# A change to a kernel

A Trainium2 kernel in raw Bass. Each change is traced through the code before it is run; then its result is given, and at the end why.

## The inputs

From the reference program:

~~~python
kernel_name = 'mk_gnn_resnorm_d4_gnn_r16_1344f4'
~~~

The reference program's inputs, by name, type and shape:

~~~text
x: float32 [3125, 128]
src: int32 [53125]
dst: int32 [53125]
edge_attr_32: float32 [53125, 32]
edge_attr_32_n2: float32 [53125, 32]
edge_type_16: int32 [53125]
edge_type_8: int32 [53125]
L0_gnn_W1: float32 [4, 128, 128]
L0_gnn_b1: float32 [4, 128]
L0_gnn_W2: float32 [4, 128, 128]
L0_gnn_b2: float32 [4, 128]
L1_gnn_W: float32 [8, 128, 128]
L1_gnn_root: float32 [128, 128]
L1_gnn_bias: float32 [128]
L2_gnn_weight: float32 [8, 128, 128]
L2_gnn_comp: float32 [16, 8]
L2_gnn_attn_w1: float32 [320, 128]
L2_gnn_attn_b1: float32 [128]
L2_gnn_attn_w2: float32 [128, 1]
L2_gnn_attn_b2: float32 [1]
L2_gnn_update: float32 [128, 128]
L3_gnn_W: float32 [8, 128, 128]
L3_gnn_bias_term: float32 [8, 128]
L3_gnn_gate_weight: float32 [8, 128, 1]
L3_gnn_gate_bias: float32 [8, 1]
L3_gnn_loop_weight: float32 [128, 128]
~~~

## The kernel

This version passes the check below. Parts that the changes do not touch are left out, as marked.

~~~python
import concourse.bass as bass
from concourse import mybir
from contextlib import ExitStack
F32 = mybir.dt.float32
BF16 = mybir.dt.bfloat16
I32 = mybir.dt.int32
I16 = mybir.dt.int16
ALU = mybir.AluOpType
ACT = mybir.ActivationFunctionType
AXX = mybir.AxisListType.X
P = 128
N = 3125
E = 53125
D = 128
DE = 32
BLOCKS = -(-N // P)
NP = BLOCKS * P
LASTN = N - (BLOCKS - 1) * P
TILES = -(-E // P)
STEPS = TILES + BLOCKS - 1
TQ, TC = 104, 4
LAYERS = 4
F = 16
SMALL = 13
TW = TC * P
R1, R2, R3, BASES = 8, 16, 8, 8
EPS = 1e-5
G, NB = 6, 3
# ... lines 29 to 33 left out
WAITS, PLACES, WROW = SPT, SPT + 6, 2 * SPT + 8
# ... lines 35 to 37 left out
AHEAD_T = 3
RING, RW = AHEAD_T * TPT, D + 16
CHUNKS = (TURNS - 1) * len(SIZES) + 2
# ... lines 41 to 49 stand in the diff
FG, FNB = 5, 5
FIT = -(-(TILES + FBLOCKS - 1) // (FG * FNB))
FSTEPS = FIT * FG * FNB
# ... lines 53 to 62 left out
PARTS3 = 3
KB = 512
CH = -(-NA // KB)
# ... lines 66 to 70 left out
EARLY_SETS, SETW = 3, 9
# ... lines 72 to 77 left out
FULLQ, ENDQ = E // TW, E % TW
EVENQ = FULLQ // 16 * 16
# ... lines 80 to 106 left out
def gnn(nc, x, src, dst, ea1, ea2, et16, et8, g0w1, g0b1, g0w2, g0b2, g1w, g1root, g1bias,
        g2w, g2comp, g2aw1, g2ab1, g2aw2, g2ab2, g2upd, g3w, g3bias, g3gw, g3gb, g3loop, out):
    with ExitStack() as ctx:
# ... lines 110 to 114 left out
        def sem(name):
            return ctx.enter_context(nc.semaphore(name))
# ... lines 117 to 124 left out
        adj = sb("adj", [P, BLOCKS, NA], BF16)
        big = adj[:, :, :].rearrange("p h n -> p (h n)").bitcast(F32)
        used = [0]
        def carve(shape, dt=F32):
            w = 1
            for k in shape[1:]:
                w *= k
            words = -(-w // 2) if dt == BF16 else w
            assert used[0] + words <= BLOCKS * NA // 2
            a = big[0:shape[0], used[0]:used[0] + words]
            used[0] += words
            if dt != F32:
                a = a.bitcast(dt)
            if len(shape) == 3:
                a = a.rearrange("p (a b) -> p a b", a=shape[1])
            elif len(shape) == 4:
                a = a.rearrange("p (a b c) -> p a b c", a=shape[1], b=shape[2])
            return a
# ... lines 143 to 148 stand in the diff
        key1 = carve([P, TILES], BF16)
# ... lines 150 to 155 stand in the diff
        LOWB = -(-used[0] * 2 // NA)
        assert LOWB < 10
# ... lines 158 to 160 left out
        ring = carve([P, RING, RW])
# ... lines 162 to 178 left out
        carry = carve([TQ, 4 * R1])
        carryT = carve([R1, 4 * TQ])
        before8 = carve([R1, 2, TQ + 1])
        added = carve([TQ, 2 * R1])
        total_at = used[0]
# ... lines 184 to 198 stand in the diff
        y1 = carve([P, D])
        bst1 = carve([P, 6])
# ... lines 201 to 208 left out
        used[0] = 0
# ... lines 210 to 247 left out
        feat = sb("feat", [P, NP + PARTS3 * NP // 2])
        hT = feat[:, 0:NP]
        yb = hT[:, 0:SETW * D].rearrange("p (q f) -> p q f", q=SETW)
        idx8 = hT[:, SETW * D:SETW * D + TILES].bitcast(I32)
        o0 = SETW * D + TILES
        bst = hT[:, o0:o0 + 6 * SETW].rearrange("p (q w) -> p q w", q=SETW)
        bag = hT[:, o0 + 6 * SETW:o0 + 8 * SETW].rearrange("p (q w) -> p q w", q=SETW)
        std, rstd = hT[:, o0 + 8 * SETW:o0 + 9 * SETW], hT[:, o0 + 9 * SETW:o0 + 10 * SETW]
        xTb = hT[:, o0 + 10 * SETW:o0 + 10 * SETW + 4 * D].rearrange("p (s f) -> p s f", s=4)
# ... lines 257 to 272 stand in the diff
        foh = feat[:, 0:o1].bitcast(BF16).rearrange("p (g j k) -> p g j k", g=FNB, j=FG)
        flo = feat[:, o1:o2].bitcast(BF16).rearrange("p (g n j) -> p g n j", g=FNB, j=FG)
        col_io = feat[:, o2:o3].bitcast(I16)
        fkey = feat[:, o3:o3 + FW]
        check_out = feat[0:1, o3 + FW:o3 + FW + CHECKW]
# ... lines 278 to 294 left out
        tile8 = sb("tile8", [P, TILES], I16)
# ... lines 296 to 315 left out
        ident = sb("ident", [P, P])
# ... lines 317 to 321 left out
        misc = ps("misc", [P, KB])
# ... lines 323 to 325 left out
        pads_set = sem("pads_set")
# ... lines 327 to 364 left out
        near_pads = sem("near_pads")
        near_in = sem("near_in")
        counting = sem("counting")
        carry_ready = sem("carry_ready")
        carry_ps = sem("carry_ps")
        added_ready = sem("added_ready")
        added_ps = sem("added_ps")
# ... lines 372 to 377 stand in the diff
        hot_ready = sem("hot_ready")
        nodes_set = sem("nodes_set")
# ... lines 380 to 392 left out
        x3_ready = sem("x3_ready")
        sum_ready = sem("sum_ready")
        low_free = sem("low_free")
# ... lines 396 to 408 left out
        gmsgs_in = [sem(f"gmsgs_in{c}") for c in range(NB)]
# ... lines 410 to 513 left out
        def _(sp):
# ... lines 515 to 518 left out
            for k, a in ((1, src), (2, et8), (3, et16)):
                sp.dma_start(ids_i[0:EVENQ, k, :], a[0:EVENQ * TW].rearrange("(q e) -> q e", q=EVENQ)).then_inc(ids_in, 16)
            sp.dma_start(later_i[0:EVENQ, :],
                         dst[COUNT_MAX:COUNT_MAX + EVENQ * TW].rearrange("(q e) -> q e", q=EVENQ)).then_inc(ids_in, 16)
            sp.wait_ge(pads_set, 3)
            for k, a in ((1, src), (2, et8), (3, et16)):
                sp.dma_start(ids_i[EVENQ:FULLQ, k, :], a[EVENQ * TW:FULLQ * TW].rearrange("(q e) -> q e", e=TW)).then_inc(ids_in, 16)
                sp.dma_start(ids_i[FULLQ:TQ, k, 0:ENDQ], a[FULLQ * TW:E].rearrange("(q e) -> q e", q=1)).then_inc(ids_in, 16)
            sp.dma_start(later_i[EVENQ:FULLQ, :],
                         dst[COUNT_MAX + EVENQ * TW:COUNT_MAX + FULLQ * TW].rearrange("(q e) -> q e", e=TW)).then_inc(ids_in, 16)
            sp.dma_start(later_i[FULLQ:TQ, 0:ENDQ - COUNT_MAX],
                         dst[COUNT_MAX + FULLQ * TW:E].rearrange("(q e) -> q e", q=1)).then_inc(ids_in, 16)
            def every_tile(at_, n):
                return bass.AP(dst.tensor, dst.offset + at_, [[TILES * P, 1], [P, n]])
            sp.dma_start(firsts_i, every_tile(0, TILES)).then_inc(ends_in, 16)
            sp.dma_start(lasts_i[:, 0:TILES - 1], every_tile(P - 1, TILES - 1)).then_inc(ends_in, 16)
            sp.dma_start(lasts_i[:, TILES - 1:TILES], every_tile(E - 1, 1)).then_inc(ends_in, 16)
# ... lines 536 to 547 left out
            sp.dma_start(unc[0:LASTN, (CH - 1) % 2, 0, :], x[(BLOCKS - 1) * P:N]).then_inc(xc_in[(CH - 1) % 2], 16)
            hold(sp, peak_set, 1)
            peak_sp = load_peak(mybir.EngineType.SP)
            sp.sem_inc(slice_out, 1)
# ... lines 552 to 554 left out
            def layers(general):
                for l in range(LAYERS):
# ... lines 557 to 564 stand in the diff
                        sp.dma_start(wrel[:, :, z * SL:(z + 1) * SL].rearrange("r d o -> d r o"), sl_out).then_inc(slice_out, 16)
                    if l < LAYERS - 2:
                        sp.wait_ge(prep_ready, 2 * l + 2)
                        matrices(l + 1)
                    elif l == LAYERS - 2:
                        sp.wait_ge(un_ready, made(l, CH))
                        sp.dma_start(wmat, g0w2[l + 1:l + 2].rearrange("l d o -> (l d) o")).then_inc(wmat_in, 16)
                        sp.dma_start(wrow, g0b2[l + 1:l + 2].rearrange("l d -> (l d)").partition_broadcast(P)).then_inc(wmat_in, 16)
            sp.wait_ge(xt_ps, CH - 1)
            matrices(0)
            with sp.If(peak_sp > 0):
# ... lines 576 to 582 stand in the diff
                sp.dma_start(o[0:EVENQ, :], a[0:EVENQ * TW].rearrange("(q e) -> q e", q=EVENQ)).then_inc(lists_in, 16)
                sp.dma_start(o[EVENQ:FULLQ, :], a[EVENQ * TW:FULLQ * TW].rearrange("(q e) -> q e", e=TW)).then_inc(lists_in, 16)
                sp.dma_start(o[FULLQ:TQ, 0:ENDQ], a[FULLQ * TW:E].rearrange("(q e) -> q e", q=1)).then_inc(lists_in, 16)
# ... lines 586 to 589 left out
            sp.dma_start(tab1[:, 0:R1 * D].rearrange("p (r o) -> p r o", r=R1), g1w.rearrange("r d o -> d r o")).then_inc(tab_in, 16)
            sp.dma_start(tab1[:, R1 * D:(R1 + 1) * D], g1root).then_inc(tab_in, 16)
            sp.dma_start(rows[:, 0, :], g1bias.partition_broadcast(P)).then_inc(tab_in, 16)
            def normalized_rows(b, n):
                sp.wait_ge(xnorm_set, b + n)
# ... lines 595 to 610 stand in the diff
            sp.wait_ge(sum_ready, 2 * LAYERS)
            for o, a in ((rows[:, 1, :], g2ab1.partition_broadcast(P)),
# ... lines 613 to 625 left out
            sp.wait_ge(slice_out, SLICES * 16 + 1)
# ... lines 627 to 629 left out
            with sp.If(peak_sp > 0):
                for b in range(BLOCKS):
                    sp.wait_ge(gprod_free, 2 * b + 2)
                    sp.dma_start(rows1[b * P:(b + 1) * P], stage[:, b % SLOTS, 0:R1 * D]).then_inc(grows_out[b % SLOTS], 16)
            sp.dma_start(tab[:, 0:R3 * D].rearrange("p (r o) -> p r o", r=R3), g3w.rearrange("r d o -> d r o")).then_inc(tab3_in, 16)
            sp.dma_start(tab[:, R3 * D:(R3 + 1) * D], g3loop).then_inc(tab3_in, 16)
            for s in range(3):
                sp.sem_inc(table0_set[s], 1)
                sp.sem_inc(out_done[s], 1)
# ... lines 639 to 675 left out
        def _(pool):
# ... lines 677 to 795 left out
            def released(ph):
                for r in range(AHEAD_T):
                    for c in range(len(SIZES)):
                        for _ in range(TURNS // 3 + (1 if r == 0 and c < 2 else 0)):
                            pool.sem_inc(msgs_in[r][c], 16 * SIZES[c])
# ... lines 801 to 809 left out
            def of_pairs():
                for n in range(2):
                    pool.indirect_dma_start(xe[:, n, :], None, table0,
# ... lines 813 to 827 stand in the diff
                        for s in range(3):
                            pool.wait_ge(table0_set[s], USES2[s] * 16 + 1)
                        pool.wait_ge(small_in, SMALL * 16)
                    if general:
                        if ph == 2:
                            of_pairs()
                        if weight is not None:
                            pool.wait_ge(weights_set, ph)
                        general_gathers(LAYERS - 1 + ph, idx, table, weight)
                        pool.wait_ge(ggroup_free, (LAYERS + ph) * GROUPS + NB)
# ... lines 838 to 856 left out
        def _(pe):
            pe.sem_inc(fstep_done, AHEAD)
            pe.sem_inc(xTb_ready, 2)
# ... lines 860 to 948 left out
            def general_sums(z, nodes_first, degrees):
                def body(t):
                    sizes = groups_of(t)
                    blk = load_row(t, 0, sum(sizes), (BLOCKS - 1) * P)
                    for c, n in enumerate(sizes):
# ... lines 954 to 956 left out
                        for j in range(n):
                            at_ = blk[c * sizes[0] + j]
# ... lines 959 to 984 left out
            def layer_rows(l, c):
                pe.wait_ge(rT_ready, l * CH + c + 1)
# ... lines 987 to 994 left out
            def turn_matrix(l):
                pe.wait_ge(w_in, 32 * (l + 1))
                pe.wait_ge(un_ready, made(l, 0))
                nc.tensor.transpose(misc[:, 0:D], w2l, ident[:, :]).then_inc(prep_ps, 1)
            def join_matrices(l):
                pe.wait_ge(prep_ready, 2 * l + 1)
                nc.tensor.matmul(misc[:, D:2 * D], w2T, w1l, start=True, stop=True)
                nc.tensor.matmul(misc[:, 2 * D:3 * D], b2b, w1l, start=True, stop=True).then_inc(prep_ps, 1)
            def general_layers():
# ... lines 1004 to 1007 left out
                for l in range(LAYERS):
# ... lines 1009 to 1014 left out
                    for b in range(BLOCKS):
                        nc.tensor.matmul(acc[:, b * P:(b + 1) * P], un[:, b, :], ident[:, :],
                                         start=False, stop=True, skip_group_check=True)
                    general_sums(l, False, False)
# ... lines 1019 to 1025 stand in the diff
                def block_sums(l, chunks, b, begin):
                    pe.wait_ge(x3_ready, b + (l * BLOCKS + 1))
                    for s in range(PARTS3):
                        for c in chunks:
                            last = nc.tensor.matmul(acc[:, c * KB:c * KB + chunk(c)], x3[:, s, bass.ds(b, 1), :].rearrange("p b f -> p (b f)"),
                                                    adj[:, bass.ds(b, 1), c * KB:c * KB + chunk(c)].rearrange("p b n -> p (b n)"),
                                                    start=(begin and s == 0), stop=True, skip_group_check=True)
                    return last
                def early(l, a, b):
                    if a == 0:
                        block_sums(l, range(0, 4), 0, True)
                    with pe.Fori(max(a, 1), b) as k:
                        block_sums(l, range(0, 4), k, False)
                def late(l, a, b):
                    if a == 0:
                        block_sums(l, range(4, CH), 0, True)
                    with pe.Fori(max(a, 1), b) as k:
                        block_sums(l, range(4, CH), k, False)
                for l in range(LAYERS):
                    if l == 0:
# ... lines 1046 to 1056 left out
                        early(l, 14, 18)
                        x_rows(5)
                        x_columns(6)
# ... lines 1060 to 1079 stand in the diff
                    if l < LAYERS - 1:
                        for c in range(4):
                            late(l, 4 * c, 4 * c + 4)
# ... lines 1083 to 1094 stand in the diff
                            last = nc.tensor.transpose(misc[:, c * TQ:(c + 1) * TQ], key_b[:, c * P:(c + 1) * P], ident[0:TQ, 0:TQ])
                        last.then_inc(key_ps, 1)
                        late(l, 16, BLOCKS - 1)
                    block_sums(l, range(4, CH), BLOCKS - 1, False).then_inc(sum_ready, 1)
                for c in range(4, CH):
# ... lines 1100 to 1105 stand in the diff
                o = acc[:, (b % 4) * KB:(b % 4) * KB + D]
                nc.tensor.matmul(o, xTb[:, b % 4, :], tab1[:, R1 * D:(R1 + 1) * D], start=True, stop=False)
                nc.tensor.matmul(o, ones[0:1, :], rows[0:1, 0, :], start=False, stop=True).then_inc(root_full, 1)
# ... lines 1109 to 1112 left out
            def turned_rows(general):
                for b in range(BLOCKS):
# ... lines 1115 to 1117 left out
                    nc.tensor.transpose(acc[:, o:o + P], xn[:, b, :], ident[:, :]).then_inc(tp_full, 1)
# ... lines 1119 to 1128 left out
            def transposed(ph, b):
# ... lines 1130 to 1134 left out
                nc.tensor.transpose(turned_at(ph, b), xo[:, b.r, :], ident[:, :]).then_inc(xT_ps, 1)
# ... lines 1136 to 1220 left out
            def sums(ph, t):
                sizes = groups_of(t)
                width = D + 1 if ph == 2 else D
# ... lines 1224 to 1231 left out
                place = load_row(t, PLACES, sum(sizes), (RING - 1) * RW)
# ... lines 1233 to 1254 left out
            def one_pass(ph, general):
# ... lines 1256 to 1268 left out
                if general:
# ... lines 1270 to 1274 left out
                    for _ in range(GROUPS1 if ph == 1 else GROUPS):
                        pe.sem_inc(group_free, 1)
# ... lines 1277 to 1284 left out
            def edge_weights():
                pe.wait_ge(carry_ready, 1)
                for n in range(4):
                    last = nc.tensor.transpose(misc[0:R1, n * TQ:(n + 1) * TQ], carry[:, n * R1:(n + 1) * R1], ident[0:TQ, 0:TQ])
                last.then_inc(carry_ps, 1)
                pe.wait_ge(added_ready, 1)
                for n in range(2):
                    last = nc.tensor.transpose(misc[0:TQ, n * R1:(n + 1) * R1], before8[:, n, n:n + TQ], ident[0:R1, 0:R1])
                last.then_inc(added_ps, 1)
                pe.wait_ge(weights_ready, 1)
                for c in range(TC):
                    last = nc.tensor.transpose(misc[:, c * TQ:(c + 1) * TQ], total[:, 0, c * P:(c + 1) * P], ident[0:TQ, 0:TQ])
                last.then_inc(weights_ps, 1)
                pe.wait_ge(weights_set, 1)
            def pair_weights():
# ... lines 1300 to 1305 left out
                nc.tensor.matmul(misc[0:F, 0:D], xeT[:, F:2 * F], wattn[:, 1, :], start=False, stop=False)
                nc.tensor.matmul(misc[0:F, 0:D], feT[:, :], wattn[0:HALF, 2, :], start=False, stop=True).then_inc(h_ps_full, 1)
                pe.wait_ge(alpha_ready, 2)
                nc.tensor.matmul(misc[:, 0:F], alphab[:, :], ident[0:F, 0:F], start=True, stop=True).then_inc(h_ps_full, 1)
# ... lines 1310 to 1316 stand in the diff
                else:
                    first_pass()
# ... lines 1319 to 1335 left out
        def _(act):
            nc.scalar.preload_act_table(ACT.Copy)
            act.wait_ge(iota_set, 7)
            for t, by in zip(idents, SCALES):
                nc.scalar.activation(t[:, :], ident[0:TQ, 0:TQ], ACT.Copy, scale=float(by)).then_inc(idents_set, 1)
# ... lines 1341 to 1344 left out
            for k, by in enumerate((3, RING)):
                nc.scalar.activation(turn_f[0:1, k, :], turn_i[0:1, k, :], ACT.Copy, scale=-float(by)).then_inc(places_set, 1)
            for n, t in enumerate((tile8, tile16)):
                act.wait_ge(tiles_ps, n + 1)
                nc.scalar.activation(t[:, :].rearrange("p (q c) -> p c q", c=TC),
                                     misc[:, 0:TILES].rearrange("p (c q) -> p c q", c=TC), ACT.Copy).then_inc(tiles_set, 1)
# ... lines 1351 to 1534 left out
        def _(dve):
# ... lines 1536 to 1663 left out
            def split_chunk(l, c, u):
# ... lines 1665 to 1676 left out
                nc.vector.engine_nop().then_inc(x3_ready, nb)
# ... lines 1678 to 1687 left out
            def general_hots(z):
                dve.wait_ge(ggroup_free, z * GROUPS + NB)
                def body(t):
                    sizes = groups_of(t)
                    for c, n in enumerate(sizes):
                        dve.wait_ge(ggroup_free, z * GROUPS + t.num(NB, c + 1))
                        one_hot(hot[:, c, 0:n, :], node_iob[:, :], t.num(SPT, c * sizes[0]), n).then_inc(ghot_ready, 1)
                turns(dve, body)
            def merge(l):
# ... lines 1697 to 1701 left out
                nc.vector.tensor_copy(l0c[:, 0:2 * D], misc[:, D:3 * D]).then_inc(prep_ready, 1)
                dve.wait_ge(prep_ready, 2 * l + 2)
            keying = [0]
            def key_link(ins):
                keying[0] += 1
# ... lines 1707 to 1713 stand in the diff
                dve.wait_ge(firsts_in, 16)
                key_link(nc.vector.tensor_single_scalar(firsts, firsts, 4, ALU.arith_shift_right))
                nc.vector.tensor_single_scalar(walk1[:, :, 0], firsts, FB - 1, ALU.bitwise_and)
# ... lines 1717 to 1722 stand in the diff
                key_link(nc.vector.tensor_single_scalar(et_l, dst_l, FB - 1, ALU.bitwise_and))
                key_link(nc.vector.tensor_copy(key_a, et_l))
                key_link(nc.vector.scalar_tensor_tensor(key_b, key_b, float(FB), key_a, ALU.mult, ALU.add))
                key_link(nc.vector.tensor_single_scalar(dst_l, dst_l, 4, ALU.arith_shift_right))
                key_link(nc.vector.tensor_copy(key_a, dst_l))
# ... lines 1728 to 1733 stand in the diff
                                      misc[:, 0:TILES].rearrange("p (c q) -> p c q", c=TC)).then_inc(key1_set, 1)
            def updates(l, general):
                last = l == LAYERS - 1
                if last:
                    dve.wait_ge(wmat_in, 48)
                for c in range(CH):
# ... lines 1740 to 1745 left out
                    nc.vector.tensor_tensor(o, own[0:n_, 0:nb * D].rearrange("p (b f) -> p b f", f=D),
                                            wrow[0:n_, :].unsqueeze(1).to_broadcast([n_, nb, D]), ALU.add).then_inc(un_ready, 1)
# ... lines 1748 to 1757 left out
            def join_parts(l):
# ... lines 1759 to 1762 left out
                dve.sem_inc(joined, 1)
                general_hots(l)
                hold(dve, gtable_set, l * 16 + 16)
            def layers(general):
                for l in range(LAYERS):
                    if l < LAYERS - 1:
                        merge(l)
# ... lines 1770 to 1775 stand in the diff
            def norm(i):
                b, n_ = SETS[i]
                nc.vector.tensor_tensor(yb[:, 0:n_, :], un[:, b:b + n_, :], xn[:, b:b + n_, :], ALU.add).then_inc(chain, 1)
                hold(dve, chain, i * CPS + 1)
                for q in range(n_):
                    ins = nc.vector.bn_stats(bst[:, q, :], yb[:, q, :])
                ins.then_inc(chain, 1)
                hold(dve, chain, i * CPS + 2)
                for q in range(n_):
                    ins = nc.vector.bn_aggr(bag[:, q, :], bst[:, q, :])
                ins.then_inc(bag_ready, 1)
                dve.wait_ge(std_ready, i + 1)
                nc.vector.reciprocal(rstd[:, 0:n_], std[:, 0:n_]).then_inc(chain, 1)
                hold(dve, chain, i * CPS + 3)
                for q in range(n_):
                    nc.vector.tensor_scalar(xn[:, b + q, :], yb[:, q, :], bag[:, q, 0:1], rstd[:, q:q + 1],
                                            ALU.subtract, ALU.mult).then_inc(xnorm_set, 1)
# ... lines 1793 to 1803 left out
            def kind_hots(t, c):
                j = PARTS_AT[c]
                for i, n_ in enumerate(PIECES[c]):
                    k = 2 * c + i
                    at_ = t.num(NP1, k - HOTS1)
# ... lines 1809 to 1852 left out
            def block_sum(ph, t, b, general):
# ... lines 1854 to 1863 left out
                else:
                    c = 1 if t is None else 0
                    at_ = At(BLOCKS // 3, 0) if t is None else t
# ... lines 1867 to 1955 left out
            def counted(ins):
                n_count[0] += 1
                ins.then_inc(counting, 1)
                dve.wait_ge(counting, n_count[0])
# ... lines 1960 to 1967 stand in the diff
                    nc.vector.tensor_single_scalar(of_kind[:, r, :], kinds, float(r), ALU.is_equal)
                nc.vector.tensor_tensor(edge_k[:, 2:3], near[:, 1:2], near[:, TW:TW + 1], ALU.is_equal)
# ... lines 1970 to 1982 left out
                nc.vector.tensor_scalar(carry[:, 3 * R1:4 * R1], bwd[:, :, 0], edge_k[:, 0:1], None, ALU.mult).then_inc(carry_ready, 1)
                counted(nc.vector.memset(before8[:, :, :], 0.0))
                dve.wait_ge(carry_ps, 1)
                counted(nc.vector.tensor_copy(carryT[:, :], misc[0:R1, 0:4 * TQ]))
                nc.vector.tensor_tensor_scan(before8[:, 0, 1:TQ + 1], carryT[:, 0:TQ], carryT[:, TQ:2 * TQ], 0.0, ALU.mult, ALU.add)
                nc.vector.tensor_tensor_scan(before8[:, 1, 0:TQ][:, ::-1], carryT[:, 2 * TQ:3 * TQ][:, ::-1], carryT[:, 3 * TQ:4 * TQ][:, ::-1],
                                             0.0, ALU.mult, ALU.add).then_inc(added_ready, 1)
# ... lines 1990 to 1995 left out
                dve.wait_ge(added_ps, 1)
# ... lines 1997 to 2007 left out
                nc.vector.reciprocal(own, own).then_inc(weights_ready, 1)
                dve.wait_ge(weights_ps, 1)
                nc.vector.tensor_copy(w1[:, :].rearrange("p (q c) -> p c q", c=TC),
                                      misc[:, 0:TILES].rearrange("p (c q) -> p c q", c=TC)).then_inc(weights_set, 1)
# ... lines 2012 to 2020 left out
            def pair_weights():
# ... lines 2022 to 2031 left out
                for r in range(R2):
                    if r == 0:
                        counted(nc.vector.tensor_scalar(w2[:, :], rel16[:, :], float(r), alphar[:, r:r + 1], ALU.is_equal, ALU.mult))
                    else:
                        counted(nc.vector.tensor_scalar(w1[:, :], rel16[:, :], float(r), alphar[:, r:r + 1], ALU.is_equal, ALU.mult))
                        counted(nc.vector.tensor_tensor(w2[:, :], w2[:, :], w1[:, :], ALU.add))
                nc.vector.engine_nop().then_inc(weights_set, 1)
# ... lines 2039 to 2048 stand in the diff
                    dve.wait_ge(prod_free[1], BLOCKS)
                    dve.wait_ge(prod_free[3], BLOCKS)
# ... lines 2051 to 2057 left out
            with dve.If(peak_dve > 0):
                nc.vector.tensor_copy(idx0[:, :], tile8[:, :]).then_inc(counting, 1)
                dve.wait_ge(counting, 1)
                nc.vector.tensor_single_scalar(idx0[:, :], idx0[:, :], 3, ALU.arith_shift_right).then_inc(idx0_set, 1)
# ... lines 2062 to 2093 left out
~~~

## The check

Each version is built for the chip and then run in the instruction-level simulator with its race detector on. The run must end, and the outputs must be finite and agree with the reference within bounds. A version can fail by a data race, a semaphore race, a deadlock, NaN or inf, wrong values, a read of memory that it has not written, or a refusal by the build. The simulator fills memory that was never written with NaN and refuses most reads of bytes that still belong to an earlier tile. The race detector takes semaphore waits and drains, with what follows from them, as order. Queue order serves between TensorE's matmuls and transposes, except in the row-tile case below; on another engine it does not order a compute instruction's write after an earlier compute instruction's read, whatever the distance. It also counts as data races, when nothing orders them, two engines on one PSUM bank and 32-partition quadrant, reads included; two matmuls from different row tiles of one tiling mode into one bank and quadrant; and two Pool instructions in which different Q7 cores both read or both write the same 16 partitions, the cores being counted from each operand's start partition. A wait on an engine's compute instruction covers its earlier compute instructions. Most reads of SBUF or PSUM bytes last written under another tensor's name are refused, padding included.

## Change 1, to the kernel above

~~~diff
--- before.py
+++ after.py
@@ -41,9 +41,11 @@
 FIRST = AHEAD_T * len(SIZES)
 BANK3 = 3
 NODES_BANK = 6
+KP, UNIT = R1 // 2, 4096
 SL = 8
 SLICES = D // SL
 SLOPS = 2 * BASES - 1
+EARLY_SLICES = (range(0, 6), range(6, 11), range(11, 16), ())
 FB = 16
 NA = -(-N // (2 * FB)) * 2 * FB
 FBLOCKS = NA // FB
@@ -143,6 +145,22 @@
         hot_at = used[0]
         hot = carve([P, NB, G, P])
         un = carve([P, BLOCKS, D])
+        w1 = carve([P, TILES])
+        near_at = used[0]
+        near_i = carve([TQ, TW + 2], I32)
+        kinds_i = carve([TQ, TW], I32)
+        rel16, w2 = (big[:, near_at + i * (TW + 2):near_at + i * (TW + 2) + TILES] for i in range(2))
+        masks_at = used[0]
+        in_first, in_last = carve([TQ, TW], BF16), carve([TQ, TW], BF16)
+        joins = carve([TQ, TW + 2], BF16)
+        pair_k, odd_k, unit_k = carve([TQ, TW], BF16), carve([TQ, TW], BF16), carve([TQ, TW], BF16)
+        ends_run = unit_k
+        b3row = big[:, masks_at:masks_at + R3 * D].rearrange("p (r o) -> p r o", r=R3)
+        assert masks_at + R3 * D <= used[0]
+        passed = carve([TQ, 4 * KP])
+        extra = carve([TQ, 2 * KP])
+        row_k = carve([TQ, 8])
+        LOWA = -(-used[0] * 2 // NA)
         xn = carve([P, BLOCKS, D])
         tab1 = carve([P, (R1 + 1) * D])
         rows = carve([P, 3, D])
@@ -150,6 +168,13 @@
         idx0 = carve([P, TILES], I32)
         hot1 = big[:, hot_at:hot_at + HOTS1 * 3 * WIDE].rearrange("p (s j k) -> p s j k", s=HOTS1, j=3)
         assert HOTS1 * 3 * WIDE <= NB * G * P + BLOCKS * D
+        runs_at = hot_at + 4 * TW
+        run = big[0:TQ, runs_at:runs_at + KP * TW].rearrange("q (r e) -> q r e", r=KP)
+        own_k = big[0:TQ, runs_at + KP * TW:runs_at + KP * TW + KP * TW // 2].bitcast(BF16).rearrange("q (r e) -> q r e", r=KP)
+        passedT = big[0:KP, runs_at + KP * TW:runs_at + KP * TW + 4 * TQ]
+        before4 = big[0:KP, runs_at + KP * TW + 4 * TQ:runs_at + KP * TW + 4 * TQ + 2 * (TQ + 1)].rearrange("r (z q) -> r z q", z=2)
+        assert 4 * TQ + 2 * (TQ + 1) <= KP * TW // 2
+        assert 4 * TW + KP * TW + KP * TW // 2 <= NB * G * P + BLOCKS * D
         dst_l, et_l = (big[0:TQ, hot_at + i * TW:hot_at + (i + 1) * TW].bitcast(I32) for i in range(2))
         key_a, key_b = (big[0:TQ, hot_at + i * TW:hot_at + (i + 1) * TW] for i in range(2, 4))
         assert 4 * TW <= NB * G * P
@@ -184,15 +209,10 @@
         total = carve([TQ, 4, TW])
         agg_t = big[:, total_at:total_at + 4 * KB].rearrange("p (b r f n) -> p b r f n", b=2, r=R1, f=P // FB)
         assert total_at + 4 * KB <= used[0]
-        w1 = carve([P, TILES])
-        w2 = carve([P, TILES])
-        rel16 = carve([P, TILES])
         gidx = carve([P, RING], I32)
         gidx2 = carve([P, NB, G], I32)
         tab = carve([P, (R3 + 1) * D + R3])
         tab2 = carve([P, (R2 + 1) * D])
-        b3row = carve([P, R3, D])
-        gwrow = carve([P, R3, D])
         gbrow = carve([P, R3])
         gcon = carve([P, R3])
         b2att = carve([P, 1])
@@ -257,16 +277,15 @@
         assert o0 + 10 * SETW <= 4 * KB and o0 + 10 * SETW + 4 * D <= NP
         x3 = feat[:, NP:].bitcast(BF16).rearrange("p (s b f) -> p s b f", s=PARTS3, b=BLOCKS)
         o0 = NP
-        near_i = feat[0:TQ, o0:o0 + TW + 2].bitcast(I32)
-        near = feat[0:TQ, o0 + TW + 2:o0 + 2 * (TW + 2)]
-        kinds_i = feat[0:TQ, o0 + 2 * (TW + 2):o0 + 3 * TW + 4].bitcast(I32)
-        kinds = feat[0:TQ, o0 + 3 * TW + 4:o0 + 3 * TW + 4 + TW // 2].bitcast(BF16)
-        o0 += 3 * TW + 4 + TW // 2
+        near = feat[0:TQ, o0:o0 + TW + 2]
+        kinds = feat[0:TQ, o0 + TW + 2:o0 + TW + 2 + TW // 2].bitcast(BF16)
+        o0 += TW + 2 + TW // 2
         same = feat[0:TQ, o0:o0 + TW // 2 + 1].bitcast(BF16)
         o0 += TW // 2 + 2
         of_kind = feat[0:TQ, o0:o0 + R1 * TW // 2].bitcast(BF16).rearrange("q (r e) -> q r e", r=R1)
         edge_k = feat[0:TQ, o0 + R1 * TW // 2:o0 + R1 * TW // 2 + 4]
-        assert o0 + R1 * TW // 2 + 4 <= NP + PARTS3 * NP // 2
+        gwrow = feat[:, o0 + R1 * TW // 2 + 4:o0 + R1 * TW // 2 + 4 + R3 * D].rearrange("p (r o) -> p r o", r=R3)
+        assert o0 + R1 * TW // 2 + 4 + R3 * D <= NP + PARTS3 * NP // 2
         o1 = FNB * FG * FCOLS // 2
         o2 = o1 + FNB * FG * P // 2
         o3 = o2 + FCOLS // 2
@@ -372,6 +391,7 @@
         weights_ready = sem("weights_ready")
         weights_ps = sem("weights_ps")
         weights_set = sem("weights_set")
+        tallying = sem("tallying")
         ends_ready = sem("ends_ready")
         idents_set = sem("idents_set")
         places_set = sem("places_set")
@@ -557,8 +577,7 @@
                     if general:
                         sp.wait_ge(joined, l + 1)
                         sp.dma_start(table0.rearrange("(b p) f -> p b f", p=P), un[:, :, :]).then_inc(gtable_set, 16)
-                    for q in range(SLICES // LAYERS):
-                        z = l * (SLICES // LAYERS) + q
+                    for z in (range(4 * l, 4 * l + 4) if general else EARLY_SLICES[l]):
                         sp.wait_ge(slice_step, z * SLOPS + 1)
                         sp.dma_start(sl_in, g2w[:, :, z * SL:(z + 1) * SL].rearrange("b d o -> d b o")).then_inc(basis_in, 16)
                         sp.wait_ge(slice_step, (z + 1) * SLOPS + 1)
@@ -576,7 +595,17 @@
                 layers(True)
             with sp.Else():
                 layers(False)
-            sp.wait_ge(low_free, 1)
+            def edges_from(a, at_, rows_, width):
+                return bass.AP(a.tensor, a.offset + at_, [[TW, rows_], [1, width]])
+            sp.wait_ge(near_pads, 1)
+            sp.dma_start(near_i[1:EVENQ + 1, :], edges_from(dst, TW - 1, EVENQ, TW + 2)).then_inc(near_in, 16)
+            sp.dma_start(near_i[EVENQ + 1:FULLQ, :], edges_from(dst, (EVENQ + 1) * TW - 1, FULLQ - EVENQ - 1, TW + 2)).then_inc(near_in, 16)
+            sp.dma_start(near_i[0:1, 1:TW + 2], edges_from(dst, 0, 1, TW + 1)).then_inc(near_in, 16)
+            sp.dma_start(near_i[FULLQ:TQ, 0:ENDQ + 1], edges_from(dst, FULLQ * TW - 1, 1, ENDQ + 1)).then_inc(near_in, 16)
+            sp.dma_start(kinds_i[0:EVENQ, :], edges_from(et8, 0, EVENQ, TW)).then_inc(near_in, 16)
+            sp.dma_start(kinds_i[EVENQ:FULLQ, :], edges_from(et8, EVENQ * TW, FULLQ - EVENQ, TW)).then_inc(near_in, 16)
+            sp.dma_start(kinds_i[FULLQ:TQ, 0:ENDQ], edges_from(et8, FULLQ * TW, 1, ENDQ)).then_inc(near_in, 16)
+            sp.wait_ge(x3_ready, LAYERS * BLOCKS)
             sp.dma_start(firsts, every_tile(0, TILES)).then_inc(firsts_in, 16)
             sp.wait_ge(key_pads, 1)
             for o, a in ((dst_l, dst), (et_l, et8)):
@@ -595,16 +624,6 @@
                 sp.dma_start(tablex[b * P:(b + n) * P].rearrange("(b p) f -> p b f", p=P), xn[:, b:b + n, :]).then_inc(tablex_set, 16)
             for b, n in SETS[0:EARLY_SETS]:
                 normalized_rows(b, n)
-            def edges_from(a, at_, rows_, width):
-                return bass.AP(a.tensor, a.offset + at_, [[TW, rows_], [1, width]])
-            sp.wait_ge(near_pads, 1)
-            sp.dma_start(near_i[1:EVENQ + 1, :], edges_from(dst, TW - 1, EVENQ, TW + 2)).then_inc(near_in, 16)
-            sp.dma_start(near_i[EVENQ + 1:FULLQ, :], edges_from(dst, (EVENQ + 1) * TW - 1, FULLQ - EVENQ - 1, TW + 2)).then_inc(near_in, 16)
-            sp.dma_start(near_i[0:1, 1:TW + 2], edges_from(dst, 0, 1, TW + 1)).then_inc(near_in, 16)
-            sp.dma_start(near_i[FULLQ:TQ, 0:ENDQ + 1], edges_from(dst, FULLQ * TW - 1, 1, ENDQ + 1)).then_inc(near_in, 16)
-            sp.dma_start(kinds_i[0:EVENQ, :], edges_from(et8, 0, EVENQ, TW)).then_inc(near_in, 16)
-            sp.dma_start(kinds_i[EVENQ:FULLQ, :], edges_from(et8, EVENQ * TW, FULLQ - EVENQ, TW)).then_inc(near_in, 16)
-            sp.dma_start(kinds_i[FULLQ:TQ, 0:ENDQ], edges_from(et8, FULLQ * TW, 1, ENDQ)).then_inc(near_in, 16)
             for b, n in SETS[EARLY_SETS:]:
                 normalized_rows(b, n)
             AW = 2 * D
@@ -813,15 +832,16 @@
                                             bass.IndirectOffsetOnAxis(ap=fidx[:, n:n + 1], axis=0)).then_inc(xe_in, 16)
             def passes(general):
                 pool.wait_ge(low_free, 1)
+                nc.gpsimd.memset(near_i[:, :], -1).then_inc(pads_set, 1)
+                pool.wait_ge(pads_set, 5)
+                nc.gpsimd.memset(kinds_i[:, :], 0).then_inc(near_pads, 1)
+                pool.wait_ge(near_pads, 1)
                 nc.gpsimd.memset(et_l[96:TQ, :], 0).then_inc(pads_set, 1)
                 nc.gpsimd.memset(dst_l[96:TQ, :], -1).then_inc(pads_set, 1)
-                pool.wait_ge(pads_set, 6)
+                pool.wait_ge(pads_set, 7)
                 pool.sem_inc(key_pads, 1)
+                pool.wait_ge(low_free, 2)
                 nc.gpsimd.memset(xn[:, BLOCKS - 1, :], 0.0).then_inc(xpad_set, 1)
-                pool.wait_ge(sum_ready, 2 * LAYERS)
-                nc.gpsimd.memset(near_i[:, :], -1).then_inc(pads_set, 1)
-                pool.wait_ge(pads_set, 7)
-                nc.gpsimd.memset(kinds_i[:, :], 0).then_inc(near_pads, 1)
                 for ph, table, idx, weight in ((1, table1, idx8, w1), (2, table2, tile16, w2), (3, table3, idx8, None)):
                     table_written(ph, general)
                     if ph == 2:
@@ -1019,7 +1039,7 @@
                     hold(pe, ggroup_free, l * GROUPS + (GROUPS + NB))
                     pe.sem_inc(sum_ready, 2)
                     if l == LAYERS - 1:
-                        pe.sem_inc(low_free, 1)
+                        pe.sem_inc(low_free, 2)
                     for c in range(CH):
                         layer_rows(l, c)
             def dense_layers():
@@ -1060,20 +1080,30 @@
                         early(l, 18, 21)
                         x_rows(6)
                     else:
-                        early(l, 0, 3)
+                        early(l, 0, 2)
                         layer_rows(l - 1, 4)
-                        early(l, 3, 6)
+                        early(l, 2, 4)
                         layer_rows(l - 1, 5)
-                        early(l, 6, 9)
+                        early(l, 4, LOWA)
                         layer_rows(l - 1, 6)
-                        early(l, 9, 21)
+                        if l == LAYERS - 1:
+                            late(l, 0, LOWA - 1)
+                            block_sums(l, range(4, CH), LOWA - 1, False).then_inc(low_free, 1)
+                            early(l, LOWA, LOWB)
+                            late(l, LOWA, LOWB - 1)
+                            block_sums(l, range(4, CH), LOWB - 1, False).then_inc(low_free, 1)
+                            early(l, LOWB, 15)
+                            carries_turned()
+                            early(l, 15, 17)
+                            extras_turned()
+                            early(l, 17, BLOCKS - 1)
+                        else:
+                            early(l, LOWA, 21)
                     if l < LAYERS - 1:
                         turn_matrix(l)
                         early(l, 21, 23)
                         join_matrices(l)
                         early(l, 23, BLOCKS - 1)
-                    else:
-                        early(l, 21, BLOCKS - 1)
                     block_sums(l, range(0, 4), BLOCKS - 1, False).then_inc(sum_ready, 1)
                     if l == 0:
                         pe.wait_ge(un_ready, made(0, 0))
@@ -1083,12 +1113,13 @@
                             layer_rows(l, c)
                         late(l, 16, BLOCKS - 1)
                     else:
-                        late(l, 0, LOWB - 1)
-                        block_sums(l, range(4, CH), LOWB - 1, False).then_inc(low_free, 1)
+                        weights_turned()
+                        late(l, LOWB, LOWB + 1)
+                        pe.wait_ge(weights_set, 1)
                         for c in range(4):
                             layer_rows(l, c)
-                            late(l, LOWB + c, LOWB + c + 1)
-                        late(l, LOWB + 4, 16)
+                            late(l, LOWB + c + 1, LOWB + c + 2)
+                        late(l, LOWB + 5, 16)
                         pe.wait_ge(key_ready, 1)
                         pe.wait_ge(un_ready, made(l, 1))
                         for c in range(TC):
@@ -1100,6 +1131,21 @@
                     if c == 5:
                         pe.wait_ge(key1_set, 1)
                     layer_rows(LAYERS - 1, c)
+            def carries_turned():
+                pe.wait_ge(carry_ready, 1)
+                for n in range(4):
+                    last = nc.tensor.transpose(misc[0:KP, n * TQ:(n + 1) * TQ], passed[:, n * KP:(n + 1) * KP], ident[0:TQ, 0:TQ])
+                last.then_inc(carry_ps, 1)
+            def extras_turned():
+                pe.wait_ge(added_ready, 1)
+                for n in range(2):
+                    last = nc.tensor.transpose(misc[0:TQ, n * KP:(n + 1) * KP], before4[:, n, n:n + TQ], ident[0:KP, 0:KP])
+                last.then_inc(added_ps, 1)
+            def weights_turned():
+                pe.wait_ge(weights_ready, 1)
+                for c in range(TC):
+                    last = nc.tensor.transpose(misc[:, c * TQ:(c + 1) * TQ], run[:, 0, c * P:(c + 1) * P], ident[0:TQ, 0:TQ])
+                last.then_inc(weights_ps, 1)
             def root_rows(b, general):
                 pe.wait_ge(xTb_ready, b + 3)
                 after(pe, root_free, b - 3)
@@ -1310,7 +1356,8 @@
             def passes(general):
                 hold(pe, un_ready, made(LAYERS, 0))
                 turned_rows(general)
-                edge_weights()
+                if general:
+                    edge_weights()
                 pe.wait_ge(tab2_in, 32)
                 if general:
                     one_pass(1, general)
@@ -1707,7 +1754,7 @@
                 ins.then_inc(key_ready, 1)
                 dve.wait_ge(key_ready, keying[0])
             def first_walk():
-                dve.wait_ge(low_free, 1)
+                dve.wait_ge(low_free, 2)
                 nc.vector.tensor_copy(idx0[:, :], tile8[:, :]).then_inc(counting, 1)
                 dve.wait_ge(counting, 1)
                 nc.vector.tensor_single_scalar(idx0[:, :], idx0[:, :], 3, ALU.arith_shift_right).then_inc(idx0_set, 1)
@@ -1717,6 +1764,7 @@
                 key_link(nc.vector.tensor_scalar(firsts, firsts, 1.0, None, ALU.add))
                 key_link(nc.vector.tensor_single_scalar(walk1[:, :, 1], firsts, FB - 1, ALU.bitwise_and))
                 key_link(nc.vector.tensor_scalar(walk1[:, :, :], walk1[:, :, :], float(P), None, ALU.mult))
+                weights_taken()
                 dve.wait_ge(lists_in, 6 * 16)
                 fine = key_a.rearrange("q (c p) -> q c p", c=TC)
                 key_link(nc.vector.tensor_copy(key_b, et_l))
@@ -1728,6 +1776,80 @@
                 own = et_l.bitcast(F32).rearrange("q (c p) -> q c p", c=TC)
                 key_link(nc.vector.tensor_tensor(own, fine, fine[:, :, 0:1].to_broadcast([TQ, TC, P]), ALU.subtract))
                 key_link(nc.vector.scalar_tensor_tensor(key_b, et_l.bitcast(F32), float(P), key_b, ALU.mult, ALU.add))
+            tallied = [0]
+            def tally(ins):
+                tallied[0] += 1
+                ins.then_inc(tallying, 1)
+                dve.wait_ge(tallying, tallied[0])
+            def early_weights():
+                dve.wait_ge(near_in, 7 * 16)
+                here = near_i[:, 1:TW + 1]
+                odd_i, total_i = run[:, 0, :].bitcast(I32), near_i[:, 0:TW]
+                nc.vector.tensor_tensor(joins[:, 0:TW + 1], near_i[:, 1:TW + 2], near_i[:, 0:TW + 1], ALU.is_equal)
+                nc.vector.tensor_copy(row_k[:, 3:4], near_i[:, 1:2])
+                nc.vector.tensor_copy(row_k[:, 4:5], near_i[:, TW:TW + 1])
+                tally(nc.vector.tensor_single_scalar(odd_i, kinds_i, 1, ALU.bitwise_and))
+                nc.vector.tensor_copy(odd_k, odd_i)
+                tally(nc.vector.tensor_single_scalar(kinds_i, kinds_i, 1, ALU.arith_shift_right))
+                nc.vector.tensor_copy(pair_k, kinds_i)
+                nc.vector.tensor_scalar(unit_k, odd_k, float(UNIT - 1), 1.0, ALU.mult, ALU.add)
+                nc.vector.tensor_scalar(in_first, here, row_k[:, 3:4], None, ALU.is_equal)
+                nc.vector.tensor_scalar(in_last, here, row_k[:, 4:5], None, ALU.is_equal)
+                nc.vector.tensor_tensor(row_k[:, 2:3], row_k[:, 3:4], row_k[:, 4:5], ALU.is_equal)
+                nc.vector.tensor_copy(row_k[:, 0:1], joins[:, 0:1])
+                tally(nc.vector.tensor_copy(row_k[:, 1:2], joins[:, TW:TW + 1]))
+                nc.vector.memset(joins[:, 0:1], 0.0)
+                tally(nc.vector.memset(joins[:, TW:TW + 1], 0.0))
+                for r in range(KP):
+                    last = nc.vector.scalar_tensor_tensor(own_k[:, r, :], pair_k, float(r), unit_k, ALU.is_equal, ALU.mult)
+                tally(last)
+                nc.vector.tensor_scalar(ends_run, joins[:, 1:TW + 1], -1.0, 1.0, ALU.mult, ALU.add)
+                for r in range(KP):
+                    last = nc.vector.tensor_tensor_scan(run[:, r, :], joins[:, 0:TW], own_k[:, r, :], 0.0, ALU.mult, ALU.add)
+                tally(last)
+                nc.vector.tensor_scalar(passed[:, KP:2 * KP], run[:, :, TW - 1], row_k[:, 1:2], None, ALU.mult)
+                tally(nc.vector.tensor_tensor(run[:, :, :], run[:, :, :], ends_run.unsqueeze(1).to_broadcast([TQ, KP, TW]), ALU.mult))
+                for r in range(KP):
+                    last = nc.vector.tensor_tensor_scan(run[:, r, ::-1], joins[:, 1:TW + 1][:, ::-1], run[:, r, ::-1], 0.0, ALU.mult, ALU.add)
+                tally(last)
+                for z in range(2):
+                    nc.vector.tensor_tensor(passed[:, 2 * z * KP:(2 * z + 1) * KP], row_k[:, 1 - z:2 - z].to_broadcast([TQ, KP]),
+                                            row_k[:, 2:3].to_broadcast([TQ, KP]), ALU.mult)
+                nc.vector.tensor_scalar(passed[:, 3 * KP:4 * KP], run[:, :, 0], row_k[:, 0:1], None, ALU.mult).then_inc(carry_ready, 1)
+                tally(nc.vector.memset(before4[:, :, :], 0.0))
+                dve.wait_ge(carry_ps, 1)
+                tally(nc.vector.tensor_copy(passedT[:, :], misc[0:KP, 0:4 * TQ]))
+                nc.vector.tensor_tensor_scan(before4[:, 0, 1:TQ + 1], passedT[:, 0:TQ], passedT[:, TQ:2 * TQ], 0.0, ALU.mult, ALU.add)
+                nc.vector.tensor_tensor_scan(before4[:, 1, 0:TQ][:, ::-1], passedT[:, 2 * TQ:3 * TQ][:, ::-1], passedT[:, 3 * TQ:4 * TQ][:, ::-1],
+                                             0.0, ALU.mult, ALU.add).then_inc(added_ready, 1)
+                dve.wait_ge(added_ps, 1)
+                tally(nc.vector.tensor_copy(extra[:, :], misc[0:TQ, 0:2 * KP]))
+                for z, place in ((0, in_first), (1, in_last)):
+                    for r in range(KP):
+                        last = nc.vector.scalar_tensor_tensor(run[:, r, :], place, extra[:, z * KP + r:z * KP + r + 1], run[:, r, :],
+                                                              ALU.mult, ALU.add)
+                    tally(last)
+                for r in range(KP):
+                    last = nc.vector.scalar_tensor_tensor(run[:, r, :], pair_k, float(r), run[:, r, :], ALU.is_equal, ALU.mult)
+                tally(last)
+                tally(nc.vector.tensor_tensor(run[:, 0:2, :], run[:, 0:2, :], run[:, 2:4, :], ALU.add))
+                tally(nc.vector.tensor_tensor(run[:, 0, :], run[:, 0, :], run[:, 1, :], ALU.add))
+                tally(nc.vector.tensor_copy(total_i, run[:, 0, :]))
+                high_i, low_i = run[:, 1, :].bitcast(I32), run[:, 2, :].bitcast(I32)
+                nc.vector.tensor_single_scalar(high_i, total_i, 12, ALU.arith_shift_right)
+                tally(nc.vector.tensor_single_scalar(low_i, total_i, UNIT - 1, ALU.bitwise_and))
+                high, low = run[:, 3, :], run[:, 0, :]
+                nc.vector.tensor_copy(high, high_i)
+                tally(nc.vector.tensor_copy(low, low_i))
+                tally(nc.vector.tensor_tensor(high, high, low, ALU.subtract))
+                tally(nc.vector.tensor_tensor(high, high, odd_k, ALU.mult))
+                tally(nc.vector.tensor_tensor(low, low, high, ALU.add))
+                tally(nc.vector.tensor_scalar(low, low, 1.0, None, ALU.max))
+                nc.vector.reciprocal(low, low).then_inc(weights_ready, 1)
+            def weights_taken():
+                dve.wait_ge(weights_ps, 1)
+                nc.vector.tensor_copy(w1[:, :].rearrange("p (q c) -> p c q", c=TC),
+                                      misc[:, 0:TILES].rearrange("p (c q) -> p c q", c=TC)).then_inc(weights_set, 1)
             def first_keys():
                 dve.wait_ge(key_ps, 1)
                 nc.vector.tensor_copy(key1[:, :].rearrange("p (q c) -> p c q", c=TC),
@@ -1770,6 +1892,7 @@
                     if general:
                         join_parts(l)
                     elif l == LAYERS - 1:
+                        early_weights()
                         first_walk()
                     updates(l, general)
             CPS, CPB = 4, 4
@@ -1960,8 +2083,6 @@
             def edge_weights():
                 dve.wait_ge(near_in, 7 * 16)
                 nc.vector.tensor_copy(kinds, kinds_i)
-                nc.vector.tensor_copy(idx8[:, :], tile8[:, :])
-                nc.vector.memset(ring[:, :, D:D + 1], 1.0)
                 counted(nc.vector.tensor_copy(near, near_i))
                 counted(nc.vector.tensor_tensor(same[:, 0:TW + 1], near[:, 1:TW + 2], near[:, 0:TW + 1], ALU.is_equal))
                 for r in range(R1):
@@ -2039,10 +2160,11 @@
             def passes(general):
                 dve.wait_ge(un_ready, made(LAYERS, 0))
                 norm(EARLY_SETS)
+                nc.vector.tensor_copy(idx8[:, :], tile8[:, :])
+                nc.vector.memset(ring[:, :, D:D + 1], 1.0)
                 if general:
                     table1_copies()
-                edge_weights()
-                if general:
+                    edge_weights()
                     one_pass(1, general)
                 else:
                     first_pass()
~~~

### Trace

1. The hunks in order.
   - Constants `KP`=4, `UNIT`=4096 and `EARLY_SLICES`.
   - New carves in `adj`: `w1`, `near_i`, `kinds_i`, masks, `passed`, `extra`, `row_k`, and `LOWA`. `b3row`, `rel16` and `w2` are overlaid on them.
   - `run`, `own_k`, `passedT` and `before4` are overlaid on `hot`/`un`.
   - `gwrow` moves into `feat`.
   - New semaphore `tallying`.
   - SP: slice split; `near_in` loads moved up; `firsts` gated by `x3_ready`.
   - Pool: memsets reordered.
   - PE: `low_free` gets two steps; early/late order changes at the last layer; three transpose helpers use `misc`.
   - DVE: `early_weights`, `weights_taken`; `edge_weights` only when general.

2. Space. NA=3136, so one block of `adj` is 1568 words.
   - `hot` 0..2304, `un` ..5504, `w1` ..5920, `near_i` ..6434, `kinds_i` ..6946.
   - `in_first`/`in_last` ..7458, `joins` (257 words) ..7715, three masks ..8483, small ones ..8515. LOWA = ceil(17030/3136) = 6.
   - `xn` ..11715, `tab1` ..12867, `rows` ..13251, `key1` ..13459, `idx0` ..13875. LOWB = ceil(27750/3136) = 9, which meets `assert LOWB < 10`.
   - `run` 2048..4096 and `own_k` ..5120 are below 5504.
   - `gwrow` ends at 3200+514+256+258+2048+4+1024 = 7304, below 8000. `b3row` ends at 7970, below 8515.
   - All asserts hold.

3. Is adjacency overwritten while PE still reads it? At l=3, PE runs chunks 0-3 over blocks 0-5, then `late(l, 0, LOWA - 1)` and block 5 with `.then_inc(low_free, 1)`. Blocks 6-8 follow with the second increment. TensorE completes in order, so each increment covers all seven chunks of those blocks. Pool waits `low_free, 1` before `near_i`, and 2 before `xn`. DVE's `run` writes stand behind `near_in`, hence behind `near_pads` and `low_free` 1. `idx0` stands behind `dve.wait_ge(low_free, 2)`. The order is closed.

4. Do the block sums still cover everything once? Early: 0-5, 6-8, 9-14, 15-16, 17-23, then 24. Late: 0-5, 6-8, 9, then 10-13 in the loop, 14-15, 16-23, 24. Block 0 alone carries `begin=True`. Complete.

5. Can the earlier `late(l, 0, ...)` overwrite banks 4-6 too soon? Formerly it followed all 25 early blocks, so x3 of the whole previous layer was ready. Now PE's own `x3_ready` waits reach only 81 beforehand. `layer_rows(l - 1, 4..6)` all precede it and wait `rT_ready`, so the old sums have left acc, provided `rT` copies them. The output place of `layer_rows` stands in lines left out. The wait `made(l, 1)` before the key transposes and the key wait at c=5 suggest `misc` for chunks 0 and 5. Whether chunk 4 or 6 uses a bank 4-6, and which waits guard it, is not printed. A risk remains, without a printed line showing it.

6. `misc` at the last layer. `carries_turned` waits `carry_ready`, incremented by DVE after all of `updates(2)`, so DVE's earlier reads of `misc` are covered. `extras_turned` waits `added_ready`, later than the `passedT` copy. `weights_turned` waits `weights_ready`, later than the `extra` copy. `pe.wait_ge(weights_set, 1)` precedes `layer_rows(3, 0)`. Every handover of the bank is guarded.

7. Pool counts. The passing code reached 6 after two increments, so the base is 4. Now `near_i` makes 5, and `et_l`/`dst_l` make 7, matching `pads_set, 5` and `pads_set, 7`. `near_pads` reaches 1 once. SP loads after it: seven DMAs, and DVE waits 7*16. The pad -1 stays only before the first edge and beyond the last, and 0 fills kinds beyond the end.

8. Deadlock? SP in layer 2 waits `made(2, CH)`, from DVE's `updates(2)`; layer 3 has no slices, so SP reaches the near loads. Slices 6+5+5=16, so `slice_out` still totals the same. The engine that increments `slice_step` is not printed. DVE's `early_weights` needs `near_in`, then `carry_ps`, `added_ps`; PE reaches those after x3_ready 90 and 92, which `updates(2)` gives. `firsts` waits x3_ready 100, which PE's own block 24 at l=3 also needs. `weights_taken` waits `weights_ps`, which PE posts before any wait on later DVE work. No cycle. Under the general branch the source of `x3_ready` 100 is not printed.

9. The DVE chain, by data.
   - `odd_k` is read by `unit_k` after the second tally, and `pair_k` by `own_k` after two more. `row_k[3:5]` is settled before `in_first`. `joins` is read before the tallied copy, then its edges are zeroed.
   - `ends_run` reuses `unit_k` after `tally(last)` of `own_k`. `passedT`/`before4` overlay `own_k` after the forward scans are tallied.
   - `nc.vector.tensor_scalar(passed[:, KP:2 * KP], run[:, :, TW - 1], ...)` is followed without a wait by the in-place product into `run`: a write after an earlier read. Does this race? The stated check says DVE queue order does not cover it. Yet the printed `walk1[:, :, 0]` read of `firsts`, then the in-place `firsts` increment, has the same form with no wait between and is reported clean. The two conflict, so a suspicion stays, weaker than the bare rule suggests.

10. Values. An odd kind adds 4096, an even one 1; the bf16 masks hold both exactly and fp32 holds the sums. The Trainium skill's vector page says DVE computes in fp32, exact below 2^24. `arith_shift_right` 12 and `bitwise_and` 4095 split the counts, if an even count stays below 4096. low + (high-low)*odd picks the right count. Pads of -1 join only each other, with weights that stay finite.

11. Later users. `un` is written by `updates(3)` after `weights_taken` saw `weights_ps`, so PE has read `run`. `b3row` is loaded after `sum_ready` 8, behind PE's `weights_set` wait, hence behind the mask reads. `idx8` and the ring ones move to `passes`, after `norm`, in both branches. The writer of `rel16` is not printed.

12. Weighing. The riskiest accesses are the early start on banks 4-6 (step 5) and the in-place `run` product (step 9); either would be a data race. Neither is established by the printed lines. Adjacency reuse, the riskiest new SBUF access, is closed by the two `low_free` increments, and waits, counts, space and arithmetic agree. A pass is the likelier forecast, with a data race next.

Verdict before the run: it passes the check (chance of passing: 60 in 100).

### Result

The version failed with a data race.

~~~text
RaceCondition: Single-core race (core 0)
WRITE(adj) without proper synchronization with prior op READ(adj) which is DVE instruction #1039, but this WRITE is only synchronized with DVE instructions through #1038.
Prior Instruction I-48899 : DVE TensorScalarPtr wait:S[tallying]>=6 out=[dt.float32@adj_set+8487:[[39200, 104], [1, 4]]] in=[dt.float32@adj_set+2559:[[39200, 104], [512, 4]], dt.float32@adj_set+8508:[[39200, 104], [1, 1]]] op0=AluOpType.mult reverse0=False op1=AluOpType.bypass reverse1=False apply_transpose=False is_tensor_scalar_addr=False is_scalar_tensor_tensor=False is_tensor_tensor_scan=False negate_second_output=False 
Current Instruction I-48900 : DVE TensorTensor out=[dt.float32@adj_set+2048:[[39200, 104], [1, 2048]]] in=[dt.float32@adj_set+2048:[[39200, 104], [1, 2048]], dt.bfloat16@adj_set+16454:[[78400, 104], [0, 4], [1, 512]]] op=AluOpType.mult  update:S[tallying]++1
~~~

## Trying a fix

Step 9 found it: the read #1039 (I-48899) is `passed[:, KP:2 * KP]`, and the write I-48900 is the product into `run`, ordered only through #1038. That read must be tallied. The printed `walk1[:, :, 0]` read before `firsts` changes has the same form.

~~~diff
--- before.py
+++ after.py
@@ -1761,5 +1761,5 @@
                 dve.wait_ge(firsts_in, 16)
                 key_link(nc.vector.tensor_single_scalar(firsts, firsts, 4, ALU.arith_shift_right))
-                nc.vector.tensor_single_scalar(walk1[:, :, 0], firsts, FB - 1, ALU.bitwise_and)
+                tally(nc.vector.tensor_single_scalar(walk1[:, :, 0], firsts, FB - 1, ALU.bitwise_and))
                 key_link(nc.vector.tensor_scalar(firsts, firsts, 1.0, None, ALU.add))
                 key_link(nc.vector.tensor_single_scalar(walk1[:, :, 1], firsts, FB - 1, ALU.bitwise_and))
@@ -1808,5 +1808,5 @@
                     last = nc.vector.tensor_tensor_scan(run[:, r, :], joins[:, 0:TW], own_k[:, r, :], 0.0, ALU.mult, ALU.add)
                 tally(last)
-                nc.vector.tensor_scalar(passed[:, KP:2 * KP], run[:, :, TW - 1], row_k[:, 1:2], None, ALU.mult)
+                tally(nc.vector.tensor_scalar(passed[:, KP:2 * KP], run[:, :, TW - 1], row_k[:, 1:2], None, ALU.mult))
                 tally(nc.vector.tensor_tensor(run[:, :, :], run[:, :, :], ends_run.unsqueeze(1).to_broadcast([TQ, KP, TW]), ALU.mult))
                 for r in range(KP):
~~~

Each `tally` makes DVE wait for the read before the in-place write. `tallied` supplies the matching count, and no other printed wait uses `tallying`, so no count shifts. In `early_weights` the other overwrites of `run`, `own_k`, `joins` and `near_i` stand behind a tallied read. What remains is a fault in a later phase that this stop hid, such as a reader of `w1`, `idx8` or the reused bytes in left-out lines. A pass is likelier. Chance of passing: 71 in 100.

The patched version passed the check.

The run confirms that the `tally` on the `passed` read removes the reported race and that no other fault followed; the patched version was not run on a chip. It cures the fault with real order and keeps the whole change. The `tally` on the `walk1` read was not tested alone: the starting kernel passed without it, so its need is unproven.

## Why change 1 failed

The deciding rule is in the stated check: DVE queue order does not order a write after an earlier read, whatever the distance. Both instructions are new with the change. The last wait before the read, for `tallying` at 6, covers the forward scans but not the read, and no wait stands between the read and the product. Whether a chip would be harmed is unclear: the Trainium skill's VectorE page says an op that is not held starts before the pipe drains, but the stale values it reports are reads after writes.

The trace in hindsight. Step 9 quoted the read and the stated rule, and then weakened the rule. It took the `walk1[:, :, 0]` read of `firsts`, followed by the in-place `firsts` increment, as evidence of a lenient checker. Those lines are adjacent with no wait between them, and the printed code does not explain why they pass, so they could not outweigh an explicit rule. Step 12 repeated the error by calling the race not established.

Step 5's concern about early work on banks 4 to 6 names no shown fault: the patched version keeps that order and passed. The recounts in steps 2, 4, 7 and 8 hold: LOWA 6, LOWB 9, 7304 below 8000, `pads_set` base 4, `x3_ready` 90 and 92.

To carry over. In a new DVE chain under this check, take each read whose bytes a later DVE instruction writes, in place or not and at any distance: if no wait before that write covers the reading instruction or a DVE compute instruction after it, and no drain orders the two, count that as a likely race, even where a similar pair elsewhere passes unexplained.
